# A change to a kernel

A Trainium2 kernel in raw Bass. Each change is traced through the code before it is run; then its result is given, and at the end why.

## The kernel

This version passes the check below. Parts that the changes do not touch are left out, as marked.

~~~python
from contextlib import ExitStack
import concourse.bass as bass
from concourse import mybir
F32 = mybir.dt.float32
F32R = mybir.dt.float32r
I32 = mybir.dt.int32
U32 = mybir.dt.uint32
ALU = mybir.AluOpType
ACT = mybir.ActivationFunctionType
AX = mybir.AxisListType
NB, NQ, D, DC, NK = 16, 64, 256, 192, 1601
NT = 8
KT = 13
NS = 23
KL = NK - 12 * 128
# ... lines 16 to 18 left out
    def at(self, event=None, by=1):
        self.n += by
        if event is not None:
            self.value[event] = self.n
        return self.h
    def __call__(self, event):
        return self.h, (self.value[event] if self.counted else 0)
    def now(self):
        return self.h, self.n
class Counted:
    def then_inc(self, sem, by):
        return self
class Counting:
    def wait_ge(self, sem, value):
        return None
# ... lines 34 to 43 left out
    def wait_ge(self, sem, value):
        if value > 0 and self.met.get(id(sem), 0) < value:
            self.met[id(sem)] = value
            self.e.wait_ge(sem, value)
# ... lines 48 to 62 left out
def flat(v):
    return v.rearrange("p a b -> p (a b)")
def mm(e, out, pairs, first=True, last=True):
    n = len(pairs)
    for i, (a, b) in enumerate(pairs):
        m = e.matmul(out, a, b, start=(first and i == 0), stop=(last and i == n - 1))
    return m
class Chip:
    def __init__(self, nc, d, out, ctx):
        self.nc, self.d, self.out, self.ctx, self.signals = nc, d, out, ctx, []
        self.ps = ctx.enter_context(nc.psum_tensor("ps", [128, 8, 512], F32))
# ... lines 74 to 76 left out
        self.hT = self.sb("hT", [128, 2, NT * 128])
        self.ident = self.sb("ident", [128, 128])
        self.small = self.sb("small", [128, 512])
        self.biasb, self.zeros = self.sb("biasb", [128, 256]), self.sb("zeros", [128, 256])
        cc = Carve(self.small)
        self.par, self.parq, self.mask1, self.fold = cc(128, 2), cc(128, 2), cc(128, 2), cc(128, 64)
        self.bq, self.bkc, self.bvc = cc(128, 2), cc(128, 2), cc(128, 2)
        self.eord = cc(128, 8)
        self.normw, self.qg, self.kg, self.b1c = cc(128, 2), cc(128, 8), cc(128, 8), cc(128, 8)
        self.tb1, self.tb2 = cc(128, 1)[0:64], cc(128, 2)
# ... lines 87 to 92 stand in the diff
        self.ys_d = nc.dram_tensor("sum_rows", (128 * 9, D), F32, kind="Internal").ap()
        self.in_x, self.in_const, self.in_wkv, self.in_wqo = self.sig("in_x"), self.sig("in_const"), self.sig("in_wkv"), self.sig("in_wqo")
        self.in_ctx, self.in_bias, self.zeroed = self.sig("in_ctx"), [self.sig(f"in_bias{i}") for i in range(3)], self.sig("zeroed")
        self.in_sa, self.in_ff, self.in_x1 = self.sig("in_sa"), self.sig("in_ff"), self.sig("in_x1")
        self.dv, self.ac, self.po = self.sig("dve_own"), self.sig("act_own"), self.sig("pool_own")
        self.var, self.root, self.normed = self.sig("var"), self.sig("root"), self.sig("normed")
        self.hT_turned, self.hT_act, self.hT_dve = self.sig("hT_turned"), self.sig("hT_act"), self.sig("hT_dve")
        self.biased, self.x_new = self.sig("biased"), self.sig("x_new")
        self.w_hi, self.w_lo = self.sig("w_hi"), self.sig("w_lo")
        self.split_hi, self.split_lo = self.sig("split_hi"), self.sig("split_lo")
        self.scored, self.maxed = self.sig("scored"), self.sig("maxed")
        self.exp_a, self.exp_b = self.sig("exp_a"), self.sig("exp_b")
        self.p_turned, self.p_hi, self.p_lo = self.sig("p_turned"), self.sig("p_hi"), self.sig("p_lo")
        self.summed, self.o_out, self.o_norm, self.o_turned = self.sig("summed"), self.sig("o_out"), self.sig("o_norm"), self.sig("o_turned")
        self.projected, self.a_out = self.sig("projected"), self.sig("a_out")
        self.q_made, self.q_hi, self.q_out, self.q_diag = self.sig("q_made"), self.sig("q_hi"), self.sig("q_out"), self.sig("q_diag")
    def sb(self, name, shape, dt=F32):
        return self.ctx.enter_context(self.nc.sbuf_tensor(name, shape, dt))
    def sig(self, name):
        self.signals.append(Signal(self.ctx.enter_context(self.nc.semaphore("s_" + name))))
        return self.signals[-1]
    def turn(self, e, out, v, k=128):
        return e.transpose(out, v, self.ident[0:k, 0:k])
def moments(c, e, w, tag, t):
# ... lines 117 to 122 stand in the diff
    w.wait_ge(*c.root(tag))
    e.reciprocal(c.rs, c.sd).then_inc(c.dv.at(), 1)
    if rms:
        w.wait_ge(*c.dv.now())
        e.tensor_tensor(c.ss2, c.rs, c.rs, ALU.mult).then_inc(c.dv.at(), 1)
        w.wait_ge(*c.dv.now())
        e.tensor_tensor(c.ss2, c.ss2, c.mv[:, :, 1], ALU.mult).then_inc(c.dv.at(), 1)
        w.wait_ge(*c.dv.now())
        e.tensor_scalar(c.ve, c.ss2, 1.1920929e-07, None, ALU.add).then_inc(c.var.at((tag, "rms")), 1)
        w.wait_ge(*c.root((tag, "rms")))
        e.reciprocal(c.ss2, c.sd).then_inc(c.dv.at(), 1)
        w.wait_ge(*c.dv.now())
        e.tensor_tensor(c.rs, c.rs, c.ss2, ALU.mult).then_inc(c.dv.at(), 1)
    w.wait_ge(*c.dv.now())
    for t in range(NT):
        e.tensor_scalar(c.h[:, t, :], c.x[:, t, :], c.mv[:, t, 0:1], c.rs[:, t:t + 1],
                        ALU.subtract, ALU.mult).then_inc(c.normed.at((tag, t)), 1)
def norm_act(c, e, w, tag, rms=False):
    w.wait_ge(*c.var(tag))
    e.activation(c.sd, c.ve, ACT.Sqrt).then_inc(c.root.at(tag), 1)
    if rms:
        w.wait_ge(*c.var((tag, "rms")))
        e.activation(c.sd, c.ve, ACT.Sqrt).then_inc(c.root.at((tag, "rms")), 1)
def turn_h_pe(c, e, w, tag, taken):
    n = 0
    for half in range(2):
# ... lines 149 to 157 left out
def take_h_act(c, e, w, tag):
    for n in range(4):
        half, k = n // 2, n % 2
        w.wait_ge(*c.hT_turned((tag, n)))
        e.copy(c.hT[:, k, 512 * half:512 * half + 512], c.ps[:, n % 2, :]).then_inc(c.hT_act.at((tag, n)), 1)
def latents(c, first):
    nc, d, ps, hT = c.nc, c.d, c.ps, c.hT
    arena0, arenaR0 = first
    ar, arr = Carve(arena0), Carve(arenaR0)
    c1h, c1l, c2 = [[arr(128, KT * 128) for _ in range(2)] for _ in range(3)]
    wh, wl = [{k: arr(128, 2, 256) for k in ("wk", "wv")} for _ in range(2)]
    mR, mT, onesR = arr(128, 128), [arr(128, 128) for _ in range(2)], arr(128, 128)
    W = {k: ar(128, 2, 256) for k in ("wq", "wk", "wv", "wo")}
    raw1, raw2 = [[ar(128, NK) for _ in range(2)] for _ in range(2)]
    K = [ar(128, KT * 128) for _ in range(2)]
    V = [ar(128, KT, 256) for _ in range(2)]
    P = [ar(128, 4, 512) for _ in range(3)]
    acc_d, acc_p = ar(128, 4, 128), ar(128, 4, 128)
    va, vb = ar(128, 128), ar(128, 256)
    qT = [ar(128, 2, 128) for _ in range(2)]
# ... lines 178 to 186 left out
    w_hi, w_lo = c.w_hi, c.w_lo
# ... lines 188 to 190 left out
    padded, in_ctx = c.sig("padded"), (c.in_ctx, c.sig("in_ctx_odd"))
# ... lines 192 to 200 left out
    def turns(r):
        return (r + 1) // 2 if r % 2 and 0 <= (r + 1) // 2 < N else None
    def asks(r):
        return (r + 5) // 8 if (r + 5) % 8 == 0 and 1 <= (r + 5) // 8 < NT else None
    def projects(r):
        return NT - 1 if r == LAST else (r - 9) // 8 if r >= 9 and r % 8 == 1 else None
    bank = {}
    def at(*use):
        if use not in bank:
            bank[use] = len(bank) % 8
        return bank[use]
# ... lines 212 to 245 left out
    def sp(e, w):
# ... lines 247 to 251 left out
        def load_raw(b):
            if b >= 2:
                w.wait_ge(*c.split_hi((x0, b - 2, 3)))
                w.wait_ge(*c.split_lo((x0, b - 2, 3)))
            e.dma_start(raw1[b % 2], d["ctxT"][b, 0:128, :]).then_inc(in_ctx[b % 2].at(None, 16), 16)
            e.dma_start(raw2[b % 2][0:64, :], d["ctxT"][b, 128:192, :]).then_inc(in_ctx[b % 2].at(None, 16), 16)
            e.dma_start(raw2[b % 2][64:128, :], d["ctxT"][b, 128:192, :]).then_inc(in_ctx[b % 2].at((x0, b), 16), 16)
# ... lines 259 to 269 left out
    def pe(e, w):
# ... lines 271 to 279 left out
        def keys(n, i):
            b, f, k = n // 2, slice(128 * (n % 2), 128 * (n % 2) + 128), columns(i)[0]
            H, L, h, l, m = wh["wk"], wl["wk"], c1h[b % 2], c1l[b % 2], c2[b % 2]
# ... lines 283 to 292 left out
        def vals(b, p):
            H, L, h, l, m = wh["wv"], wl["wv"], c1h[b % 2], c1l[b % 2], c2[b % 2]
# ... lines 295 to 316 left out
        def queries(tile):
            w.wait_ge(*c.hT_act((x0, 3)))
            w.wait_ge(*c.in_wqo("wo"))
            bk = take("q", tile)
            for g in range(2):
                a = mm(e, ps[:, bk, 128 * g:128 * g + 128],
                       [(W["wq"][:, k, 128 * g:128 * g + 128], hT[:, k, 128 * tile:128 * tile + 128]) for k in range(2)])
            a.then_inc(c.q_made.at((x0, tile)), 1)
            emptied[bk] = c.q_out((x0, tile))
# ... lines 326 to 381 left out
            mm(e, ps[:, bk, 0:256], [(aT[:, g, :], W["wo"][:, g, :]) for g in range(2)]).then_inc(c.projected.at((x0, tile)), 1)
# ... lines 383 to 408 left out
    def dve(e, w):
        def queries(tile):
            w.wait_ge(*c.q_made((x0, tile)))
            w.wait_ge(*c.in_const("small"))
            if tile >= 2:
                w.wait_ge(*c.q_diag((x0, 4 * tile - 5)))
            bk = at("q", tile)
            for g in range(2):
                e.tensor_scalar(qT[tile % 2][:, g, :], ps[:, bk, 128 * g:128 * g + 128], c.bq[:, g:g + 1], None,
                                ALU.add).then_inc(c.q_out.at((x0, tile) if g else None), 1)
# ... lines 419 to 500 left out
    def act(e, w):
        def split(b, i):
            k = slice(400 * i, 400 * i + 400 + (i == 3))
            w.wait_ge(*in_ctx[b % 2]((x0, b)))
            if b >= 2:
                w.wait_ge(*k_made((2 * b - 3, 3)))
                w.wait_ge(*v_made((b - 2, 6)))
            w.wait_ge(*padded("context"))
            e.copy(c1h[b % 2][:, k], raw1[b % 2][:, k]).then_inc(c.split_hi.at((x0, b, i, 1)), 1)
            e.copy(c2[b % 2][:, k], raw2[b % 2][:, k]).then_inc(c.split_hi.at((x0, b, i)), 1)
# ... lines 511 to 575 left out
    def pool(e, w):
        def split(b, i):
            k = slice(400 * i, 400 * i + 400 + (i == 3))
            w.wait_ge(*c.split_hi((x0, b, i, 1)))
            e.tensor_tensor(c1l[b % 2][:, k], raw1[b % 2][:, k], c1h[b % 2][:, k], ALU.subtract).then_inc(c.po.at(), 1)
            w.wait_ge(*c.split_hi((x0, b, i)))
            w.wait_ge(*c.po.now())
            lo = c2[b % 2][64:128, k]
            e.tensor_tensor(lo, raw2[b % 2][64:128, k], lo, ALU.subtract).then_inc(c.split_lo.at((x0, b, i)), 1)
            w.wait_ge(*c.split_lo((x0, b, i)))
        def blockdiag(n):
            b, g = n // 2, n % 2
            w.wait_ge(*c.q_out((x0, b // 2)))
            w.wait_ge(*c.in_const("small"))
            if n >= 3:
                w.wait_ge(*c.scored((x0, n - 3, 3)))
            q = qT[b // 2 % 2][:, g, 64 * (b % 2):64 * (b % 2) + 64]
            e.tensor_tensor(qd[n % 3], q.unsqueeze(1).broadcast_to([128, 2, 64]), c.parq.unsqueeze(2).broadcast_to([128, 2, 64]),
                            ALU.mult).then_inc(c.q_diag.at((x0, n)), 1)
# ... lines 595 to 610 left out
        def scale(n):
            w.wait_ge(*c.o_out((x0, 2 * n + 1)))
            if n:
                w.wait_ge(*c.o_norm((x0, n - 1)))
            e.tensor_tensor(oS, va, vb[:, 0:128], ALU.add).then_inc(c.po.at(), 1)
# ... lines 616 to 621 stand in the diff
            e.tensor_tensor(wl[k], W[k], wh[k], ALU.subtract).then_inc(w_lo.at(k), 1)
        for i in range(4):
            split(0, i)
        blockdiag(0)
        w.wait_ge(*c.in_bias[0]("in"))
        w.wait_ge(*c.normed((x0, NT - 1)))
        e.tensor_tensor(c.x[:, :, :], c.x[:, :, :], c.biasb[:, :].unsqueeze(1).broadcast_to([128, NT, D]),
                        ALU.add).then_inc(c.biased.at(x0), 1)
# ... lines 630 to 642 left out
    def ended(w):
        w.wait_ge(*c.projected((x0, NT - 1)))
        w.wait_ge(*c.dv(("moments", x0, NT - 1)))
        w.wait_ge(*c.exp_a((x0, N - 1, 3, 3)))
        w.wait_ge(*added_p((N - 1, 3)))
# ... lines 648 to 651 left out
def selfattn(c, m, ended):
    d, ps, psf, hT = c.d, c.ps, c.psf, c.hT
# ... lines 654 to 656 left out
    ar, ah = Carve(m.sa), Carve(flat(c.h[:, :, :]))
# ... lines 658 to 664 left out
    at = Carve(m.sat)
# ... lines 666 to 669 left out
    w_hi, w_lo, ones, h_hi, h_lo = c.w_hi, c.w_lo, c.sig("ones"), c.sig("h_hi"), c.sig("h_lo")
# ... lines 671 to 674 left out
    def bank(t, i):
# ... lines 676 to 678 left out
    def sp(e, w):
        ended(w)
        e.dma_start(caus, d["causal"]).then_inc(in_caus.at("in", 16), 16)
# ... lines 682 to 830 left out
        norm_dve(c, e, w, sa, rms=True)
        for half in range(2):
# ... lines 833 to 894 left out
        norm_act(c, e, w, sa, rms=True)
        for i, j in ((0, 1), (1, 0), (1, 1)):
            split_w(i, j)
        for half in range(2):
# ... lines 899 to 934 left out
    def over(w):
        w.wait_ge(*c.projected((sa, NT - 1)))
        w.wait_ge(*c.dv(("moments", sa, NT - 1)))
# ... lines 938 to 944 stand in the diff
    w1h, w1l = [arr(128, 2, 1024) for _ in range(2)]
    w2h, w2l = [arr(128, 8, 256) for _ in range(2)]
    gTh, gTl = [arr(128, 8, 1024) for _ in range(2)]
    gs = [m.ffg[:, 512 * i:512 * i + 512] for i in range(2)]
    ff = "ff"
    w_hi, w_lo = c.w_hi, c.w_lo
    up, gelu, g_hi, g_lo, down = c.sig("up"), c.sig("gelu"), c.sig("g_hi"), c.sig("g_lo"), c.sig("down")
    def sp(e, w):
        ended(w)
# ... lines 954 to 959 stand in the diff
        for n in range(16):
            half, f = n // 8, n % 8
            u, o, bank = slice(512 * half, 512 * half + 512), slice(128 * f, 128 * f + 128), 2 + n % 4
            w.wait_ge(*c.hT_dve((ff, 3)))
            w.wait_ge(*w_lo("w1"))
            if n >= 4:
                w.wait_ge(*gelu(n - 4))
            mm(e, ps[:, bank, :], [pair for k in range(2) for pair in (
                (w1h[:, k, o], hTh[:, k, u]), (w1h[:, k, o], hTl[:, k, u]), (w1l[:, k, o], hTh[:, k, u]))]).then_inc(up.at(n), 1)
        for t in range(NT):
            bank, o = 6 + t % 2, slice(128 * t, 128 * t + 128)
            w.wait_ge(*g_lo(7 if t < 4 else 15))
            w.wait_ge(*w_lo("w2"))
            if t >= 2:
# ... lines 974 to 979 stand in the diff
        for n in range(4):
            half, k = n // 2, n % 2
            u = slice(512 * half, 512 * half + 512)
            w.wait_ge(*c.hT_act((ff, n)))
            e.tensor_tensor(hTl[:, k, u], ps[:, n % 2, :], hTh[:, k, u], ALU.subtract).then_inc(c.hT_dve.at((ff, n)), 1)
        for n in range(16):
            half, f = n // 8, n % 8
            u = slice(512 * half, 512 * half + 512)
            w.wait_ge(*g_hi(n))
            e.tensor_tensor(gTl[:, f, u], gs[n % 2], gTh[:, f, u], ALU.subtract).then_inc(g_lo.at(n), 1)
        for t in range(NT):
            w.wait_ge(*down(t))
# ... lines 992 to 998 stand in the diff
        e.copy(w1h, m.fw1).then_inc(w_hi.at("w1"), 1)
        e.copy(w2h, m.fw2).then_inc(w_hi.at("w2"), 1)
        norm_act(c, e, w, ff)
        for n in range(4):
            half, k = n // 2, n % 2
            w.wait_ge(*c.hT_turned((ff, n)))
            e.copy(hTh[:, k, 512 * half:512 * half + 512], ps[:, n % 2, :]).then_inc(c.hT_act.at((ff, n)), 1)
        for n in range(16):
            half, f = n // 8, n % 8
            w.wait_ge(*up(n))
            if n >= 2:
                w.wait_ge(*g_lo(n - 2))
# ... lines 1011 to 1016 stand in the diff
            w.wait_ge(*w_hi(k))
            e.tensor_tensor(lo, v, hi, ALU.subtract).then_inc(w_lo.at(k), 1)
        w.wait_ge(*c.in_bias[1]("in"))
# ... lines 1020 to 1032 stand in the diff
    NP = H // 2
    NH = hpg * 64
    aw, ar, arr = Carve(m.wsb), Carve(m.arena), Carve(m.arenaR)
    raw2, P, rawn = aw(128, NK), aw(128, NK), aw(128, KT, 192)
    qT = [aw(128, G, 128) for _ in range(2)]
    qbd = [aw(128, H, 64) for _ in range(2)]
    oBA, oM = aw(128, G, 2, 128), ar(128, G, 128)
    On = [ar(128, 192) for _ in range(2)]
    Ol = ar(128, 192)
# ... lines 1042 to 1058 stand in the diff
        m = n - 2
        return (m // NP // 2, m % NP) if m >= 0 and m // NP % 2 == 1 else None
    def projects(n):
        m = n - 3
        return m // NP // 2 if m >= 0 and m % NP == NP - 1 and m // NP % 2 == 1 else None
# ... lines 1064 to 1122 stand in the diff
            p.then_inc(c.p_turned.at((x1, n, g)), 1)
            taken[bank] = c.p_lo((x1, n, g))
        def scores(n, i):
            b, j = n // NP, n % NP
            a = b % 2
            u = 400 if i < 3 else 402
# ... lines 1129 to 1134 stand in the diff
            w.wait_ge(*c2_lo((b, i)))
            o = ps[:, i, 0:u]
            e.matmul(o, qh[:, 0, q], c1h[a][:, k], start=True, stop=False)
            e.matmul(o, qh[:, 0, q], c1l[a][:, k], start=False, stop=False)
            e.matmul(o, ql[:, 0, q], c1h[a][:, k], start=False, stop=False)
            e.matmul(o, qh[:, 1, q], c2[a][:, k], start=False, stop=False)
            e.matmul(o, ql[:, 1, q], c2[a][:, k], start=False, stop=True).then_inc(c.scored.at((x1, n, i)), 1)
        def values(n, part):
# ... lines 1143 to 1150 stand in the diff
                e.matmul(o, PTh[:, t, :], v[:, t, 0:386], start=(t == 0), stop=False)
                e.matmul(o[:, 0:256], PTl[:, t, :], v[:, t, 0:256], start=False, stop=False)
            if part == 2:
                t = KT - 1
                e.matmul(o[:, 0:256], PTl[0:KL, t, :], v[0:KL, t, 0:256], start=False, stop=False)
                e.matmul(o, PTh[0:KL, t, :], v[0:KL, t, 0:386], start=False, stop=True).then_inc(c.summed.at((x1, n)), 1)
        def turn(n):
            w.wait_ge(*c.o_norm((x1, n)))
            w.wait_ge(*bank7[0])
            c.turn(e, ps[:, 7, 0:128], On[n % 2][:, 0:128])
            c.turn(e, ps[:, 7, 128:256], On[n % 2][:, 64:192]).then_inc(c.o_turned.at((x1, n)), 1)
            bank7[0] = o_take(n)
        def head_values(tile, g):
            w.wait_ge(*o_take((2 * tile + 1) * NP + g))
            w.wait_ge(*bank7[0])
            pairs = [(W["wv"][:, g, 0, :], oBA[:, g, 0, :]), (W["wv"][:, g, 1, :], oBA[:, g, 1, :]), (W["wv"][:, g, 2, :], oM[:, g, :])]
            mm(e, ps[:, 7, 0:128], pairs).then_inc(va_made.at((tile, g)), 1)
            bank7[0] = c.a_out((x1, tile, g))
        def project(tile):
            w.wait_ge(*c.a_out((x1, tile, G - 1)))
# ... lines 1171 to 1181 stand in the diff
                project(projects(n))
            if asks(n) is not None:
                queries(asks(n))
# ... lines 1185 to 1196 left out
            if n >= 2:
                turn(n - 2)
            if 1 <= n <= N:
# ... lines 1200 to 1205 stand in the diff
                absorb(b + 1, j)
# ... lines 1207 to 1227 stand in the diff
            w.wait_ge(*c.p_hi((x1, n, g)))
            e.tensor_tensor(lo, ps[0:k, 4 + g % 2, 0:u], hi, ALU.subtract).then_inc(c.p_lo.at((x1, n, g)), 1)
        def maximum(n, i):
            w.wait_ge(*c.scored((x1, n, i)))
# ... lines 1232 to 1234 left out
        def values(n):
# ... lines 1236 to 1243 left out
            e.scalar_tensor_tensor(On[n % 2], o[:, 0:192], r, Ol, ALU.mult, ALU.add).then_inc(c.o_norm.at((x1, n)), 1)
        def turn(n):
            b, j = n // NP, n % NP
            k = slice(64 * (b % 2), 64 * (b % 2) + 64)
            w.wait_ge(*c.o_turned((x1, n)))
            if b >= 2:
                w.wait_ge(*va_made((b // 2 - 1, j)))
            e.tensor_copy(oBA[:, j, :, k], ps[:, 7, 64:192].rearrange("p (a q) -> p a q", a=2)).then_inc(o_take.at(), 1)
            e.tensor_copy(oM[0:64, j, k], ps[0:64, 7, 0:64]).then_inc(o_take.at(), 1)
            e.tensor_copy(oM[64:128, j, k], ps[64:128, 7, 192:256]).then_inc(o_take.at(n), 1)
        def project(tile):
            w.wait_ge(*c.projected((x1, tile)))
            w.wait_ge(*c.biased(x1))
# ... lines 1257 to 1280 stand in the diff
            if n < N:
                maximum(n, 0)
# ... lines 1283 to 1286 left out
            if n < N:
                maximum(n, 2)
# ... lines 1289 to 1317 stand in the diff
            if n:
                w.wait_ge(*c.summed((x1, n - 1)))
            e.copy(flat(PTh[0:k, 4 * g:4 * g + u // 128, :]), ps[0:k, 4 + g % 2, 0:u]).then_inc(c.p_hi.at((x1, n, g)), 1)
        def head_values(tile, g):
            w.wait_ge(*va_made((tile, g)))
# ... lines 1323 to 1335 stand in the diff
                p_high(n - 1, 0)
                p_high(n - 1, 1)
                p_high(n - 1, 2)
                p_high(n - 1, 3)
            if n < N:
# ... lines 1341 to 1343 left out
                else:
                    w.wait_ge(*c.split_lo((x1, 0, 3)))
                    w.wait_ge(*c.split_hi((x1, 0, 3)))
                e.activation(P[:, 0:1200].rearrange("p (a b) -> p a b", b=400), ps[:, 0:3, 0:400], ACT.Exp,
# ... lines 1348 to 1374 stand in the diff
            if b >= 2:
                w.wait_ge(*c.summed((x1, (b - 1) * NP - 1)))
            t0, t1 = (0, 4, 7, 10)[i], (4, 7, 10, 12)[i]
            for k, t in [(128, slice(t0, t1))] + ([(KL, slice(12, 13))] if i == 3 else []):
                e.tensor_copy(o[0:k, t, 0:192], rawn[0:k, t, :]).then_inc(c.po.at(), 1)
# ... lines 1380 to 1408 stand in the diff
    ar = Carve(m.third)
# ... lines 1410 to 1439 left out
    def taken(n):
# ... lines 1441 to 1458 left out
    def sp(e, w):
        ended(w)
        for dst, k in ((tk, "t_k"), (tv, "t_v"), (tq, "t_q")):
            e.dma_start(dst, d[k]).then_inc(in_t.at(k, 16), 16)
        for dst, k in ((W1T, "t_W1T"), (W2T[0:64], "t_W2T"), (W2, "t_W2")):
            e.dma_start(dst, d[k]).then_inc(in_p.at(k, 16), 16)
        w.wait_ge(*c.zeroed("rows"))
        for dst, k in ((m.sgu, "m_sgu"), (m.sdn, "m_sdn"), (m.rw, "m_rw"), (c.zeros[:, 0:137], "mc2"), (m.mc, "mc")):
            e.dma_start(dst, d[k]).then_inc(m.in_shared.at(k, 16), 16)
        for i in range(8):
            e.dma_start(m.gu[:, 3072 * i:3072 * i + 3072], d["m_gu"][i].rearrange("p a b -> p (a b)")).then_inc(m.in_gu.at(i, 16), 16)
    def pe(e, w):
# ... lines 1471 to 1532 left out
        def second(t):
# ... lines 1534 to 1753 left out
    def over(w):
        w.wait_ge(*turned(NT - 1))
        w.wait_ge(*c.dv(("moments", tt, NT - 1)))
        w.wait_ge(*acted(NB))
        w.wait_ge(*ans(NB - 1))
    return pe, dve, act, pool, sp, over
def moe(c, m, ended):
    d, ps, hT, x = c.d, c.ps, c.hT, c.x
    gu, dn, sgu, sdn, rw = m.gu, m.dn, m.sgu, m.sdn, m.rw
    ar = Carve(m.rest)
# ... lines 1764 to 1798 left out
    def sp(e, w):
# ... lines 1800 to 1805 left out
        for half in range(2):
# ... lines 1807 to 1810 left out
    def pe(e, w):
# ... lines 1812 to 1865 left out
        def down(i):
            bank = (5, 7)[i % 2]
# ... lines 1868 to 1913 left out
    def dve(e, w):
# ... lines 1915 to 1949 left out
        def down(i):
            w.wait_ge(*y_made(i))
            if i >= 2:
                w.wait_ge(*added(i - 2))
            e.tensor_scalar(yS[i % 2], ps[:, (5, 7)[i % 2], 0:256], gate[:, i:i + 1], None, ALU.mult).then_inc(y_out.at(i), 1)
# ... lines 1955 to 1961 left out
        L = ps[:, 6, 0:64].rearrange("p (t e) -> p t e", e=8)
# ... lines 1963 to 2045 left out
        e.tensor_scalar(itu, texp[0:1, :], 7.0, 3072.0, ALU.min, ALU.mult).then_inc(routing.at("up"), 1)
        e.tensor_scalar(itd, texp[0:1, :], 7.0, 1536.0, ALU.min, ALU.mult).then_inc(routing.at("down"), 1)
# ... lines 2048 to 2094 left out
        for half in range(2):
# ... lines 2096 to 2132 left out
class Memory:
    pass
def program(nc, d, out):
    ctx = ExitStack()
    with ctx:
        c, m = Chip(nc, d, out, ctx), Memory()
        with ExitStack() as first:
            arenaR0 = first.enter_context(nc.sbuf_tensor("arenaR0", [128, 12600], F32R))
            arena0 = first.enter_context(nc.sbuf_tensor("arena0", [128, 28000], F32))
        second = ExitStack()
        m.wsb = second.enter_context(nc.sbuf_tensor("wsb", [128, 9216], F32))
# ... lines 2144 to 2146 left out
        with ExitStack() as sa_ctx:
# ... lines 2148 to 2150 left out
            m.sat = sa_ctx.enter_context(nc.sbuf_tensor("sat", [128, 7168], F32))
        wx = Carve(second.enter_context(nc.sbuf_tensor("wx", [128, 5184], F32)))
        m.X1 = dict(wq=wx(128, 2, 512), wk=wx(128, 4, 256), wv=wx(128, 4, 3, 128), wo=wx(128, 4, 256))
# ... lines 2154 to 2161 stand in the diff
        m.sgu, m.sdn, m.rw, m.mc = cs(128, 2, 512), cs(128, 2, 256), cs(128, 2, 8), cs(128, 328 + NS)
        with ExitStack() as third:
            m.third = third.enter_context(nc.sbuf_tensor("third", [128, 17400], F32))
        m.dn = c.sb("dn", [128, 8 * 1536])
        m.rest = c.sb("rest", [128, 6800])
        m.irest = c.sb("irest", [128, 72], I32)
# ... lines 2168 to 2175 stand in the diff
            x0_pe(e, w)
            sa_pe(e, w)
            ff_pe(e, w)
# ... lines 2179 to 2235 left out
def layout(np, i):
# ... lines 2237 to 2251 left out
    def col(v, n):
# ... lines 2253 to 2285 left out
    first, second = wv[:, 0::2], wv[:, 1::2]
# ... lines 2287 to 2319 left out
~~~

## The check

Each version is built for the chip and then run in the instruction-level simulator with its race detector on. The run must end, and the outputs must be finite and agree with the reference within bounds. A version can fail by a data race, a semaphore race, a deadlock, NaN or inf, wrong values, a read of memory that it has not written, or a refusal by the build. The simulator fills memory that was never written with NaN and refuses most reads of bytes that still belong to an earlier tile. The race detector takes semaphore waits and drains, with what follows from them, as order. Queue order serves between TensorE's matmuls and transposes, except in the row-tile case below; on another engine it does not order a compute instruction's write after an earlier compute instruction's read, whatever the distance. It also counts as data races, when nothing orders them, two engines on one PSUM bank and 32-partition quadrant, reads included; two matmuls from different row tiles of one tiling mode into one bank and quadrant; and two Pool instructions in which different Q7 cores both read or both write the same 16 partitions, the cores being counted from each operand's start partition. A wait on an engine's compute instruction covers its earlier compute instructions. Most reads of SBUF or PSUM bytes last written under another tensor's name are refused, padding included.

## Change 1, to the kernel above

~~~diff
--- before.py
+++ after.py
@@ -87,6 +87,7 @@
         self.lng, self.lnb = cc(128, 2), cc(128, 2)
         self.n_const = cc.off
         self.st, self.mv = cc(128, NT, 6), cc(128, NT, 2)
+        self.half = cc(128, 1)
         self.ve, self.sd, self.rs = cc(128, NT), cc(128, NT), cc(128, NT)
         self.ss2 = cc(128, NT)
         self.xs_d = nc.dram_tensor("h_rows", (128 * 9, D), F32, kind="Internal").ap()
@@ -117,6 +118,26 @@
     e.bn_stats(c.st[:, t, :], c.x[:, t, :]).then_inc(c.dv.at(), 1)
     w.wait_ge(*c.dv.now())
     e.bn_aggr(c.mv[:, t, :], c.st[:, t, :]).then_inc(c.dv.at(("moments", tag, t)), 1)
+def root_pool(c, e, w, tag, t):
+    ve, rs, s = c.ve[:, t:t + 1], c.rs[:, t:t + 1], c.ss2[:, t:t + 1]
+    w.wait_ge(*c.dv(("moments", tag, t)))
+    e.tensor_scalar(ve, c.mv[:, t, 1:2], 1e-5, None, ALU.add).then_inc(c.po.at(), 1)
+    w.wait_ge(*c.po.now())
+    w.wait_ge(*c.po("half"))
+    e.tensor_tensor(rs, ve, c.half, ALU.pow).then_inc(c.po.at(), 1)
+    w.wait_ge(*c.po.now())
+    e.tensor_tensor(s, ve, rs, ALU.mult).then_inc(c.po.at(), 1)
+    w.wait_ge(*c.po.now())
+    e.tensor_tensor(s, s, rs, ALU.mult).then_inc(c.po.at(), 1)
+    w.wait_ge(*c.po.now())
+    e.tensor_scalar(s, s, -0.5, 1.5, ALU.mult, ALU.add).then_inc(c.po.at(), 1)
+    w.wait_ge(*c.po.now())
+    e.tensor_tensor(rs, rs, s, ALU.mult).then_inc(c.po.at(("rooted", tag, t)), 1)
+    w.wait_ge(*c.po.now())
+def norm_tile(c, e, w, tag, t):
+    w.wait_ge(*c.po(("rooted", tag, t)))
+    e.tensor_scalar(c.h[:, t, :], c.x[:, t, :], c.mv[:, t, 0:1], c.rs[:, t:t + 1],
+                    ALU.subtract, ALU.mult).then_inc(c.normed.at((tag, t)), 1)
 def norm_dve(c, e, w, tag, rms=False):
     w.wait_ge(*c.dv.now())
     e.tensor_scalar(c.ve, c.mv[:, :, 1], 1e-5, None, ALU.add).then_inc(c.var.at(tag), 1)
@@ -616,6 +637,7 @@
             w.wait_ge(*c.po.now())
             w.wait_ge(*c.dv(("inverted", n)))
             e.tensor_tensor(oS, oS, rS, ALU.mult).then_inc(c.po.at(("scaled", n)), 1)
+        e.memset(c.half, -0.5).then_inc(c.po.at("half"), 1)
         e.memset(c.zeros[:, :], 0.0).then_inc(c.po.at("zeros"), 1)
         for k in ("wk", "wv"):
             w.wait_ge(*w_hi(k))
@@ -938,7 +960,7 @@
         w.wait_ge(*c.a_out((sa, NT - 1)))
         w.wait_ge(*q_unit(NT - 1))
     return pe, dve, act, pool, sp, over
-def ffn(c, m, ended):
+def ffn(c, m, ended, then):
     d, ps = c.d, c.ps
     arr = Carve(m.ffa)
     hTh, hTl = [arr(128, 2, 1024) for _ in range(2)]
@@ -954,6 +976,7 @@
         for k in ("wq", "wk", "wv", "wo"):
             e.dma_start(m.X1[k], d["x1_" + k]).then_inc(c.in_x1.at(k, 16), 16)
         e.dma_start(c.biasb[:, :], d["f_b2"].partition_broadcast(128)).then_inc(c.in_bias[1].at("in", 16), 16)
+        then.sp(e, w)
     def pe(e, w):
         ended(w)
         turn_h_pe(c, e, w, ff, c.hT_dve)
@@ -974,6 +997,7 @@
                 w.wait_ge(*c.x_new((ff, t - 2)))
             mm(e, ps[:, bank, 0:256], [pair for f in range(8) for pair in (
                 (gTh[:, f, o], w2h[:, f, :]), (gTh[:, f, o], w2l[:, f, :]), (gTl[:, f, o], w2h[:, f, :]))]).then_inc(down.at(t), 1)
+            then.pe(e, w, t)
     def dve(e, w):
         ended(w)
         norm_dve(c, e, w, ff)
@@ -992,7 +1016,8 @@
             w.wait_ge(*c.biased(ff))
             e.tensor_tensor(c.x[:, t, :], ps[:, 6 + t % 2, 0:256], c.x[:, t, :], ALU.add).then_inc(c.x_new.at((ff, t)), 1)
             w.wait_ge(*c.x_new((ff, t)))
-            moments(c, e, w, ff, t)
+            moments(c, e, w, "into x1", t)
+            then.dve(e, w, t)
     def act(e, w):
         ended(w)
         w.wait_ge(*c.in_ff("f_w2"))
@@ -1011,6 +1036,7 @@
             e.activation(gs[n % 2], ps[:, 2 + n % 4, :], ACT.Gelu, bias=c.b1c[:, f:f + 1]).then_inc(gelu.at(n), 1)
             w.wait_ge(*gelu(n))
             e.copy(gTh[:, f, 512 * half:512 * half + 512], gs[n % 2]).then_inc(g_hi.at(n), 1)
+        then.act(e, w)
     def pool(e, w):
         ended(w)
         for k, v, hi, lo in (("w1", m.fw1, w1h, w1l), ("w2", m.fw2, w2h, w2l)):
@@ -1020,13 +1046,14 @@
         w.wait_ge(*c.normed((ff, NT - 1)))
         e.tensor_tensor(c.x[:, :, :], c.x[:, :, :], c.biasb[:, :].unsqueeze(1).broadcast_to([128, NT, D]),
                         ALU.add).then_inc(c.biased.at(ff), 1)
-    def over(w):
-        w.wait_ge(*down(NT - 1))
-        w.wait_ge(*c.dv(("moments", ff, NT - 1)))
-        w.wait_ge(*g_hi(15))
-        w.wait_ge(*c.biased(ff))
-    return pe, dve, act, pool, sp, over
-def xattn(c, m, ended):
+        for t in range(NT):
+            then.pool(e, w, t)
+    def split(w):
+        w.wait_ge(*w_lo("w2"))
+    def upped(w):
+        w.wait_ge(*up(15))
+    return pe, dve, act, pool, sp, split, upped
+def xattn(c, m, ahead, sa_ended, w_split, up_ended):
     d, ps, hT, W = c.d, c.ps, c.hT, m.X1
     G, hpg = 4, 2
     H = G * hpg
@@ -1042,17 +1069,24 @@
     aT = ar(128, G, 128)
     mx4, mx = [ar(128, 4) for _ in range(2)], [ar(128, 1) for _ in range(2)]
     rc = [ar(128, 1) for _ in range(2)]
-    c1h, c1l, c2 = [[arr(128, NK + 1) for _ in range(2)] for _ in range(3)]
+    c1h, c1l, c2 = [[arr(128, NK + 1)] for _ in range(3)]
+    qh, ql = [arr(128, 2, H * 64) for _ in range(2)]
+    for v in (c1h, c1l, c2):
+        v.append(arr(128, NK + 1))
     cN = [arr(128, KT, 386) for _ in range(2)]
     PTh, PTl = [arr(128, KT, 128) for _ in range(2)]
-    qh, ql = [arr(128, 2, H * 64) for _ in range(2)]
-    x1 = "x1"
+    rawB = ar(128, NK)
+    x1, into = "x1", "into x1"
     N = NP * NB
     in_cn, c2_lo, cn_made = c.sig("in_cn"), c.sig("c2_lo"), c.sig("cn_made")
     absorbed, qa_hi, qa_lo = c.sig("absorbed"), c.sig("qa_hi"), c.sig("qa_lo")
     o_take, va_made = c.sig("o_take"), c.sig("va_made")
     def raw1(b):
-        return flat(c.h[:, :, :])[:, 0:NK] if b else P
+        return rawB if b else P
+    def q_bank(tile):
+        return 7 if tile else 1
+    def a_bank(b, g):
+        return 7 if b else 2 + g
     def piece(i):
         return slice(400 * i, 400 * i + 400 + (i == 3))
     def has_values(n):
@@ -1064,59 +1098,79 @@
     def asks(n):
         b = n // NP + 1
         return b // 2 if n % NP == 0 and b < NB and b % 2 == 0 else None
+    def turns(n):
+        return (n + 5) // 8 if (n + 5) % 8 == 0 and 1 <= (n + 5) // 8 < NT else None
+    def load_raw(e, w, b):
+        if b:
+            w.wait_ge(*c.split_hi((x1, b - 1, 3)))
+            w.wait_ge(*c.split_lo((x1, b - 1, 3)))
+            w.wait_ge(*c2_lo((b - 1, 3)))
+        e.dma_start(raw1(b), d["ctxT"][b, 0:128, :]).then_inc(c.in_ctx.at(None, 16), 16)
+        e.dma_start(raw2[0:64, :], d["ctxT"][b, 128:192, :]).then_inc(c.in_ctx.at(None, 16), 16)
+        e.dma_start(raw2[64:128, :], d["ctxT"][b, 128:192, :]).then_inc(c.in_ctx.at((x1, b), 16), 16)
+    def load_cn(e, w, b):
+        if b:
+            w.wait_ge(*cn_made((b - 1, 3)))
+        else:
+            w_split(w)
+        e.dma_start(rawn[:, 0:12, :], d["ctx"][b, 0:1536, :].rearrange("(t p) c -> p t c", p=128)).then_inc(in_cn.at(None, 16), 16)
+        e.dma_start(rawn[0:KL, 12, :], d["ctx"][b, 1536:NK, :]).then_inc(in_cn.at(b, 16), 16)
+    def sp_ahead(e, w):
+        sa_ended(w)
+        load_raw(e, w, 0)
+        load_cn(e, w, 0)
     def sp(e, w):
-        ended(w)
+        w.wait_ge(*c.biased("ff"))
         e.dma_start(c.biasb[:, :], d["x1_bo"].partition_broadcast(128)).then_inc(c.in_bias[2].at("in", 16), 16)
-        def load_raw(b):
-            if b:
-                w.wait_ge(*c.split_hi((x1, b - 1, 3)))
-                w.wait_ge(*c.split_lo((x1, b - 1, 3)))
-                w.wait_ge(*c2_lo((b - 1, 3)))
-            e.dma_start(raw1(b), d["ctxT"][b, 0:128, :]).then_inc(c.in_ctx.at(None, 16), 16)
-            e.dma_start(raw2[0:64, :], d["ctxT"][b, 128:192, :]).then_inc(c.in_ctx.at(None, 16), 16)
-            e.dma_start(raw2[64:128, :], d["ctxT"][b, 128:192, :]).then_inc(c.in_ctx.at((x1, b), 16), 16)
-        def load_cn(b):
-            if b:
-                w.wait_ge(*cn_made((b - 1, 3)))
-            else:
-                w.wait_ge(*c.dv("x1 pads"))
-            e.dma_start(rawn[:, 0:12, :], d["ctx"][b, 0:1536, :].rearrange("(t p) c -> p t c", p=128)).then_inc(in_cn.at(None, 16), 16)
-            e.dma_start(rawn[0:KL, 12, :], d["ctx"][b, 1536:NK, :]).then_inc(in_cn.at(b, 16), 16)
-        load_raw(0)
-        load_cn(0)
-        w.wait_ge(*c.hT_act((x1, 3)))
-        load_raw(1)
-        load_cn(1)
-        for b in range(2, NB):
-            load_raw(b)
-            load_cn(b)
+        for b in range(1, NB):
+            load_raw(e, w, b)
+            load_cn(e, w, b)
+    def queries_pe(e, w, tile):
+        w.wait_ge(*c.hT_act((x1, tile)))
+        w.wait_ge(*c.in_x1("wo"))
+        for g in range(G):
+            p = mm(e, ps[:, q_bank(tile), 128 * g:128 * g + 128],
+                   [(W["wq"][:, k, 128 * g:128 * g + 128], hT[:, k, 128 * tile:128 * tile + 128]) for k in range(2)])
+        p.then_inc(c.q_made.at((x1, tile)), 1)
+    def absorb_pe(e, w, b, g):
+        qs = flat(qbd[b % 2][:, g * hpg:(g + 1) * hpg, :])
+        w.wait_ge(*c.q_diag((x1, b)))
+        w.wait_ge(*c.in_x1("wo"))
+        for part in range(2):
+            p = e.matmul(ps[:, a_bank(b, g), NH * part:NH * part + NH], W["wk"][:, g, 128 * part:128 * part + 128], qs, start=True, stop=True)
+        p.then_inc(absorbed.at((b, g)), 1)
+    def turn_tile_pe(e, w, tile):
+        w.wait_ge(*c.normed((into, tile)))
+        for k in range(2):
+            p = c.turn(e, ps[:, 7 if tile else 0, 128 * k:128 * k + 128], c.h[:, tile, 128 * k:128 * k + 128])
+        p.then_inc(c.hT_turned.at((x1, tile)), 1)
+    def pe_ahead(e, w, t):
+        if t == 2:
+            turn_tile_pe(e, w, 0)
+        if t == 3:
+            queries_pe(e, w, 0)
+        if t == 5:
+            for g in range(G):
+                absorb_pe(e, w, 0, g)
     def pe(e, w):
-        bank7 = [None]
-        taken = {4: None, 5: None}
+        bank7 = [c.x_new(("ff", NT - 1))]
+        taken = {4: qa_lo((0, 2)), 5: qa_lo((0, 3))}
+        def turn_tile(tile):
+            w.wait_ge(*bank7[0])
+            turn_tile_pe(e, w, tile)
+            bank7[0] = c.hT_act((x1, tile))
         def queries(tile):
-            w.wait_ge(*c.hT_act((x1, 3)))
-            w.wait_ge(*c.in_x1("wo"))
-            if bank7[0] is not None:
-                w.wait_ge(*bank7[0])
-            for g in range(G):
-                p = mm(e, ps[:, 7, 128 * g:128 * g + 128],
-                       [(W["wq"][:, k, 128 * g:128 * g + 128], hT[:, k, 128 * tile:128 * tile + 128]) for k in range(2)])
-            p.then_inc(c.q_made.at((x1, tile)), 1)
+            w.wait_ge(*bank7[0])
+            queries_pe(e, w, tile)
             bank7[0] = c.q_out((x1, tile))
         def absorb(b, g):
-            qs = flat(qbd[b % 2][:, g * hpg:(g + 1) * hpg, :])
-            w.wait_ge(*c.q_diag((x1, b)))
-            w.wait_ge(*c.in_x1("wo"))
             w.wait_ge(*bank7[0])
-            for part in range(2):
-                p = e.matmul(ps[:, 7, NH * part:NH * part + NH], W["wk"][:, g, 128 * part:128 * part + 128], qs, start=True, stop=True)
-            p.then_inc(absorbed.at((b, g)), 1)
+            absorb_pe(e, w, b, g)
             bank7[0] = qa_lo((b, g))
         def turn_p(n, g):
             bank = 4 + g % 2
             w.wait_ge(*c.exp_b((x1, n)))
-            if taken[bank] is not None:
-                w.wait_ge(*taken[bank])
+            w.wait_ge(*taken[bank])
             for t in range(4 * g, min(4 * g + 4, KT)):
                 k = 128 if t < 12 else KL
                 p = c.turn(e, ps[0:k, bank, 128 * (t % 4):128 * (t % 4) + 128], P[:, 128 * t:128 * t + k])
@@ -1129,6 +1183,8 @@
             q, k = slice(128 * j, 128 * j + 128), slice(400 * i, 400 * i + u)
             if n:
                 w.wait_ge(*(c.exp_a if i < 3 else c.exp_b)((x1, n - 1)))
+            else:
+                w.wait_ge(*(c.hT_act((x1, 0)), c.q_out((x1, 0)), qa_lo((0, 0)), qa_lo((0, 1)))[i])
             w.wait_ge(*qa_lo((b, j)))
             w.wait_ge(*c.split_hi((x1, b, i)))
             w.wait_ge(*c.split_lo((x1, b, i)))
@@ -1143,8 +1199,7 @@
             o, v = ps[:, 6, 0:386], cN[n // NP % 2]
             if part == 0:
                 w.wait_ge(*c.p_lo((x1, n, 3)))
-                if n:
-                    w.wait_ge(*c.o_norm((x1, n - 1)))
+                w.wait_ge(*(c.o_norm((x1, n - 1)) if n else c.x_new(("ff", NT - 2))))
                 w.wait_ge(*cn_made((n // NP, 3)))
                 w.wait_ge(*c.dv("x1 pads"))
             for t in range(4 * part, 4 * part + 4):
@@ -1171,11 +1226,6 @@
             w.wait_ge(*bank7[0])
             mm(e, ps[:, 7, 0:256], [(aT[:, g, :], W["wo"][:, g, :]) for g in range(G)]).then_inc(c.projected.at((x1, tile)), 1)
             bank7[0] = c.x_new((x1, tile))
-        ended(w)
-        turn_h_pe(c, e, w, x1, c.hT_act)
-        queries(0)
-        for g in range(G):
-            absorb(0, g)
         for n in range(N + 2):
             b, j = n // NP, n % NP
             if projects(n) is not None:
@@ -1200,6 +1250,8 @@
                 values(n - 1, 0)
             if has_values(n):
                 head_values(*has_values(n))
+            if turns(n) is not None:
+                turn_tile(turns(n))
             if 1 <= n <= N:
                 values(n - 1, 1)
             if n < N and b + 1 < NB:
@@ -1207,21 +1259,37 @@
             if 1 <= n <= N:
                 values(n - 1, 2)
         project(NT - 1)
+    def split_low(e, w, b, i):
+        a, k = b % 2, piece(i)
+        w.wait_ge(*c.split_hi((x1, b, i)))
+        e.tensor_tensor(c2[a][64:128, k], raw2[64:128, k], c2[a][64:128, k], ALU.subtract).then_inc(c2_lo.at((b, i)), 1)
+    def queries_dve(e, w, tile):
+        w.wait_ge(*c.q_made((x1, tile)))
+        if tile >= 2:
+            w.wait_ge(*c.q_diag((x1, 2 * tile - 3)))
+        e.tensor_copy(qT[tile % 2], ps[:, q_bank(tile), 0:128 * G].rearrange("p (g n) -> p g n", n=128)).then_inc(c.q_out.at((x1, tile)), 1)
+    def absorb_dve(e, w, b, g):
+        k = slice(g * NH, (g + 1) * NH)
+        w.wait_ge(*qa_hi((b, g)))
+        e.tensor_tensor(ql[:, :, k], ps[:, a_bank(b, g), 0:2 * NH].rearrange("p (a c) -> p a c", c=NH), qh[:, :, k],
+                        ALU.subtract).then_inc(qa_lo.at((b, g)), 1)
+    def context_pads(e, a):
+        for v in (c1h, c1l, c2):
+            e.memset(v[a][:, NK:NK + 1].bitcast(F32), 0.0).then_inc(c.dv.at(("context pads", a)), 1)
+    def dve_ahead(e, w, t):
+        if t == 0:
+            up_ended(w)
+            context_pads(e, 0)
+        else:
+            norm_tile(c, e, w, into, t - 1)
+        if t in (1, 2, 4, 5):
+            split_low(e, w, 0, (1, 2, 4, 5).index(t))
+        if t == 3:
+            queries_dve(e, w, 0)
+        if t == 6:
+            for g in range(G):
+                absorb_dve(e, w, 0, g)
     def dve(e, w):
-        def split_low(b, i):
-            a, k = b % 2, piece(i)
-            w.wait_ge(*c.split_hi((x1, b, i)))
-            e.tensor_tensor(c2[a][64:128, k], raw2[64:128, k], c2[a][64:128, k], ALU.subtract).then_inc(c2_lo.at((b, i)), 1)
-        def queries(tile):
-            w.wait_ge(*c.q_made((x1, tile)))
-            if tile >= 2:
-                w.wait_ge(*c.q_diag((x1, 2 * tile - 3)))
-            e.tensor_copy(qT[tile % 2], ps[:, 7, 0:128 * G].rearrange("p (g n) -> p g n", n=128)).then_inc(c.q_out.at((x1, tile)), 1)
-        def absorb(b, g):
-            k = slice(g * NH, (g + 1) * NH)
-            w.wait_ge(*qa_hi((b, g)))
-            e.tensor_tensor(ql[:, :, k], ps[:, 7, 0:2 * NH].rearrange("p (a c) -> p a c", c=NH), qh[:, :, k],
-                            ALU.subtract).then_inc(qa_lo.at((b, g)), 1)
         def p_low(n, g):
             k, u = (128, 512) if g < 3 else (KL, 128)
             hi, lo = [flat(v[0:k, 4 * g:4 * g + u // 128, :]) for v in (PTh, PTl)]
@@ -1257,24 +1325,16 @@
             e.tensor_tensor(c.x[:, tile, :], ps[:, 7, 0:256], c.x[:, tile, :], ALU.add).then_inc(c.x_new.at((x1, tile)), 1)
             w.wait_ge(*c.x_new((x1, tile)))
             moments(c, e, w, x1, tile)
-        ended(w)
         for a in range(2):
             for col, v in ((192, 1.0), (193, 0.0)):
-                e.memset(cN[a][:, :, col:col + 1].bitcast(F32), v).then_inc(c.dv.at(), 1)
-            for v in (c1h, c1l, c2):
-                e.memset(v[a][:, NK:NK + 1].bitcast(F32), 0.0).then_inc(c.dv.at("x1 pads"), 1)
-        norm_dve(c, e, w, x1)
-        for i in range(4):
-            split_low(0, i)
-        queries(0)
-        for g in range(G):
-            absorb(0, g)
+                e.memset(cN[a][:, :, col:col + 1].bitcast(F32), v).then_inc(c.dv.at("x1 pads"), 1)
+        context_pads(e, 1)
         for n in range(N + 2):
             b, j = n // NP, n % NP
             if projects(n) is not None:
                 project(projects(n))
             if asks(n) is not None:
-                queries(asks(n))
+                queries_dve(e, w, asks(n))
             if 1 <= n <= N:
                 p_low(n - 1, 0)
                 p_low(n - 1, 1)
@@ -1289,29 +1349,41 @@
                 maximum(n, 3)
                 w.wait_ge(*c.dv.now())
                 e.tensor_reduce(mx[n % 2], mx4[n % 2], AX.X, ALU.max, negate=True).then_inc(c.maxed.at((x1, n)), 1)
+            if n == 0:
+                norm_tile(c, e, w, into, NT - 1)
             if n >= 2:
                 turn(n - 2)
             if n < N and b + 1 < NB:
-                split_low(b + 1, j)
-                absorb(b + 1, j)
+                split_low(e, w, b + 1, j)
+                absorb_dve(e, w, b + 1, j)
             if 1 <= n <= N:
                 values(n - 1)
         project(NT - 1)
+    def split_act(e, w, b, i):
+        a, k = b % 2, piece(i)
+        w.wait_ge(*c.in_ctx((x1, b)))
+        if b >= 2:
+            w.wait_ge(*c.scored((x1, (b - 1) * NP - 1, 3)))
+        w.wait_ge(*c.dv(("context pads", a)))
+        e.copy(c1h[a][:, k], raw1(b)[:, k]).then_inc(c.split_hi.at((x1, b, i, 1)), 1)
+        e.copy(c2[a][:, k], raw2[:, k]).then_inc(c.split_hi.at((x1, b, i)), 1)
+    def absorb_act(e, w, b, g):
+        k = slice(g * NH, (g + 1) * NH)
+        w.wait_ge(*absorbed((b, g)))
+        if b:
+            w.wait_ge(*c.scored((x1, (b - 1) * NP + g, 3)))
+        e.copy(qh[:, :, k], ps[:, a_bank(b, g), 0:2 * NH].rearrange("p (a c) -> p a c", c=NH)).then_inc(qa_hi.at((b, g)), 1)
+    def take_tile(e, w, tile):
+        w.wait_ge(*c.hT_turned((x1, tile)))
+        e.copy(hT[:, :, 128 * tile:128 * tile + 128], ps[:, 7 if tile else 0, 0:256].rearrange("p (k n) -> p k n", k=2)
+               ).then_inc(c.hT_act.at((x1, tile)), 1)
+    def act_ahead(e, w):
+        for i in range(4):
+            split_act(e, w, 0, i)
+        take_tile(e, w, 0)
+        for g in range(G):
+            absorb_act(e, w, 0, g)
     def act(e, w):
-        def split(b, i):
-            a, k = b % 2, piece(i)
-            w.wait_ge(*c.in_ctx((x1, b)))
-            if b >= 2:
-                w.wait_ge(*c.scored((x1, (b - 1) * NP - 1, 3)))
-            w.wait_ge(*c.dv("x1 pads"))
-            e.copy(c1h[a][:, k], raw1(b)[:, k]).then_inc(c.split_hi.at((x1, b, i, 1)), 1)
-            e.copy(c2[a][:, k], raw2[:, k]).then_inc(c.split_hi.at((x1, b, i)), 1)
-        def absorb(b, g):
-            k = slice(g * NH, (g + 1) * NH)
-            w.wait_ge(*absorbed((b, g)))
-            if b:
-                w.wait_ge(*c.scored((x1, (b - 1) * NP + g, 3)))
-            e.copy(qh[:, :, k], ps[:, 7, 0:2 * NH].rearrange("p (a c) -> p a c", c=NH)).then_inc(qa_hi.at((b, g)), 1)
         def p_high(n, g):
             k, u = (128, 512) if g < 3 else (KL, 128)
             w.wait_ge(*c.p_turned((x1, n, g)))
@@ -1323,13 +1395,6 @@
             if tile:
                 w.wait_ge(*c.projected((x1, tile - 1)))
             e.copy(aT[:, g, :], ps[:, 7, 0:128]).then_inc(c.a_out.at((x1, tile, g)), 1)
-        ended(w)
-        norm_act(c, e, w, x1)
-        for i in range(4):
-            split(0, i)
-        take_h_act(c, e, w, x1)
-        for g in range(G):
-            absorb(0, g)
         for n in range(N + 2):
             b, j = n // NP, n % NP
             if 1 <= n <= N:
@@ -1348,27 +1413,35 @@
                              bias=mx[n % 2]).then_inc(c.exp_a.at((x1, n)), 1)
                 e.activation(P[:, 1200:NK], ps[:, 3, 0:401], ACT.Exp, bias=mx[n % 2]).then_inc(c.exp_b.at((x1, n)), 1)
                 if b + 1 < NB:
-                    split(b + 1, j)
+                    split_act(e, w, b + 1, j)
             if has_values(n):
                 head_values(*has_values(n))
+            if turns(n) is not None:
+                take_tile(e, w, turns(n))
             if n < N and b + 1 < NB:
-                absorb(b + 1, j)
+                absorb_act(e, w, b + 1, j)
+    def split_pool(e, w, b, i):
+        a, k = b % 2, piece(i)
+        w.wait_ge(*c.split_hi((x1, b, i, 1)))
+        e.tensor_tensor(c1l[a][:, k], raw1(b)[:, k], c1h[a][:, k], ALU.subtract).then_inc(c.split_lo.at((x1, b, i)), 1)
+    def blockdiag(e, w, b):
+        i = b % 2
+        v = qT[b // 2 % 2][:, :, 64 * i:64 * i + 64]
+        w.wait_ge(*c.q_out((x1, b // 2)))
+        if b >= 2:
+            w.wait_ge(*absorbed((b - 2, G - 1)))
+        w.wait_ge(*c.in_const("small"))
+        for g in range(G):
+            a = e.tensor_tensor(qbd[i][:, g * hpg:(g + 1) * hpg, :], v[:, g, :].unsqueeze(1).broadcast_to([128, hpg, 64]),
+                                c.mask1.unsqueeze(2).broadcast_to([128, hpg, 64]), ALU.mult)
+            a.then_inc(c.q_diag.at((x1, b) if g == G - 1 else None), 1)
+    def pool_ahead(e, w, t):
+        root_pool(c, e, w, into, t)
+        if t in (0, 1, 4, 5):
+            split_pool(e, w, 0, (0, 1, 4, 5).index(t))
+        if t == 3:
+            blockdiag(e, w, 0)
     def pool(e, w):
-        def split(b, i):
-            a, k = b % 2, piece(i)
-            w.wait_ge(*c.split_hi((x1, b, i, 1)))
-            e.tensor_tensor(c1l[a][:, k], raw1(b)[:, k], c1h[a][:, k], ALU.subtract).then_inc(c.split_lo.at((x1, b, i)), 1)
-        def blockdiag(b):
-            i = b % 2
-            v = qT[b // 2 % 2][:, :, 64 * i:64 * i + 64]
-            w.wait_ge(*c.q_out((x1, b // 2)))
-            if b >= 2:
-                w.wait_ge(*absorbed((b - 2, G - 1)))
-            w.wait_ge(*c.in_const("small"))
-            for g in range(G):
-                a = e.tensor_tensor(qbd[i][:, g * hpg:(g + 1) * hpg, :], v[:, g, :].unsqueeze(1).broadcast_to([128, hpg, 64]),
-                                    c.mask1.unsqueeze(2).broadcast_to([128, hpg, 64]), ALU.mult)
-                a.then_inc(c.q_diag.at((x1, b) if g == G - 1 else None), 1)
         def split_keys(b, i):
             o = cN[b % 2]
             w.wait_ge(*in_cn(b))
@@ -1380,29 +1453,25 @@
                 w.wait_ge(*c.po.now())
                 a = e.tensor_tensor(o[0:k, t, 194:386], rawn[0:k, t, :], o[0:k, t, 0:192], ALU.subtract)
                 a.then_inc(cn_made.at((b, i)), 1)
-        ended(w)
         for i in range(4):
-            split(0, i)
-        blockdiag(0)
+            split_keys(0, i)
         w.wait_ge(*c.in_bias[2]("in"))
-        w.wait_ge(*c.normed((x1, NT - 1)))
+        w.wait_ge(*c.normed((into, NT - 1)))
         e.tensor_tensor(c.x[:, :, :], c.x[:, :, :], c.biasb[:, :].unsqueeze(1).broadcast_to([128, NT, D]),
                         ALU.add).then_inc(c.biased.at(x1), 1)
         for n in range(N):
             b, j = n // NP, n % NP
             if j == 0 and b + 1 < NB:
-                blockdiag(b + 1)
-            if n == 0:
-                for i in range(4):
-                    split_keys(0, i)
+                blockdiag(e, w, b + 1)
             if b + 1 < NB:
-                split(b + 1, j)
+                split_pool(e, w, b + 1, j)
                 split_keys(b + 1, j)
     def over(w):
         w.wait_ge(*c.projected((x1, NT - 1)))
         w.wait_ge(*c.dv(("moments", x1, NT - 1)))
         w.wait_ge(*c.a_out((x1, NT - 1, G - 1)))
         w.wait_ge(*cn_made((NB - 1, 3)))
+    ahead.pe, ahead.dve, ahead.act, ahead.pool, ahead.sp = pe_ahead, dve_ahead, act_ahead, pool_ahead, sp_ahead
     return pe, dve, act, pool, sp, over
 def memory(c, m, ended):
     d, ps, hT = c.d, c.ps, c.hT
@@ -2154,8 +2223,8 @@
         with ExitStack() as ff_ctx:
             m.ffa = ff_ctx.enter_context(nc.sbuf_tensor("ffa", [128, 28672], F32R))
             m.ffg = ff_ctx.enter_context(nc.sbuf_tensor("ffg", [128, 1024], F32))
-        m.arena = second.enter_context(nc.sbuf_tensor("arena", [128, 2400], F32))
         m.arenaR = second.enter_context(nc.sbuf_tensor("arenaR", [128, 27080], F32R))
+        m.arena = second.enter_context(nc.sbuf_tensor("arena", [128, 2400 + NK], F32))
         second.close()
         m.gu = c.sb("gu", [128, 8 * 3072])
         cs = Carve(c.sb("cs", [128, 1880 + NS]))
@@ -2168,8 +2237,9 @@
         m.in_shared, m.in_gu, m.stored = c.sig("in_shared"), c.sig("in_gu"), c.sig("stored")
         x0_pe, x0_dve, x0_act, x0_pool, x0_sp, x0_over, ctx_done = latents(c, (arena0, arenaR0))
         sa_pe, sa_dve, sa_act, sa_pool, sa_sp, sa_over = selfattn(c, m, x0_over)
-        ff_pe, ff_dve, ff_act, ff_pool, ff_sp, ff_over = ffn(c, m, sa_over)
-        x1_pe, x1_dve, x1_act, x1_pool, x1_sp, x1_over = xattn(c, m, ff_over)
+        ahead = Memory()
+        ff_pe, ff_dve, ff_act, ff_pool, ff_sp, ff_split, ff_upped = ffn(c, m, sa_over, ahead)
+        x1_pe, x1_dve, x1_act, x1_pool, x1_sp, x1_over = xattn(c, m, ahead, sa_over, ff_split, ff_upped)
         tt_pe, tt_dve, tt_act, tt_pool, tt_sp, tt_over = memory(c, m, x1_over)
         mo_pe, mo_dve, mo_act, mo_pool, mo_sp = moe(c, m, tt_over)
         def tensor(e, w):
~~~

### Trace

1. The hunks, in order.
 - `Chip`: `c.half`, one column of `small`, after `n_const`.
 - `root_pool` and `norm_tile`: per-tile 1/sqrt on Pool through `c.ve`, `c.rs`, `c.ss2`, `c.po`; DVE writes `c.h`.
 - `latents` pool: memset of `half`.
 - `ffn`: takes `then`, calls its five hooks, tags moments "into x1", and returns `split` and `upped` instead of `over`.
 - `xattn` layout: `qh`/`ql` move behind the first `c1h/c1l/c2`; `rawB` replaces `c.h` as raw buffer.
 - `xattn` work: first load, tile turn (bank 0), query (bank 1) and absorb (banks 2 to 5) move into the ff loop; later tiles turn one at a time in bank 7.
 - `program`: `arenaR` before `arena`, which grows by `NK`; new wiring.

2. Space. Stack peak: wsb 9216 + wx 5184 + arenaR 27080 + arena 4001 = 45481 words, 181924 bytes. The unchanged later phase holds gu 24576 + cs 1903 + dn 12288 + rest 6800 + irest 72 = 45639 words, 182556 bytes, over the same common tensors. The printed peak is therefore 632 bytes below one that already fitted. Lines 2144 to 2146 are left out.

3. Overlay. `arenaR` starts where `ffa` did. In `ffa`: hTh/hTl 0..4096, w1h/w1l to 8192, w2h/w2l to 12288, gTh to 20480, gTl to 28672, then ffg to 29696. In `arenaR`: c1h[0], c1l[0], c2[0] to 4806, qh to 5830, ql to 6854, second copies to 11660, cN to 21696, PTh/PTl to 25024. Does an early write hit live ff data? The early ones end at 6854, inside hTh, hTl, w1h, w1l. Their last readers are the up matmuls. DVE runs `up_ended(w)` before `context_pads(e, 0)`, Act waits `("context pads", a)`, and Pool and DVE follow `split_hi`.

4. Late writes. `context_pads(e, 1)` and the cN memsets come after DVE waited `down(7)`. Pool `split_keys(0, i)` writes cN[0] over w2l and gTh with `ended` removed; Pool has just run `root_pool` for t=7, whose wait on moments 7 follows `down(7)`. PTh writes follow `p_turned`, a PE instruction after all downs.

5. `rawB`. Arena items before it: oM 512, On 384, Ol 192, aT 512, mx4 8, mx 2, rc 2, so offset 1612. Relative to ffa this is 28692, inside `ffg`. Could the DMA of b=1 overwrite `gs` still being read? `load_raw` waits `c2_lo((0, 3))`, a DVE instruction at t=5 behind every `gTl` subtraction, and `split_hi((x1, 0, 3))`, behind every gelu and copy on Act. Both readers are covered.

6. Early DMAs into wsb. raw2 and P occupy 0..3202, rawn 3202..5698, qT 5698..6722. raw2 and P load after `sa_ended`; rawn also waits `w_lo("w2")`, which covers every Pool split of fw1 and fw2. Where `m.fw1` and `m.fw2` lie is left out, so whether raw2/P can touch them is not settled here. qT and qbd are written after `down(3)`, itself after `w_lo("w2")`.

7. The loop by hand.
 - t=0: DVE does moments 0, waits up(15), writes pads. Pool roots 0, then waits `split_hi(0,0,1)`, which Act issues after its gelu loop.
 - t=1: DVE norms tile 0 and does `split_low` 0.
 - t=2: PE turns tile 0 into bank 0.
 - t=3: PE waits `hT_act((x1,0))`, which Act raises after four splits; DVE takes q; Pool makes blockdiag 0 after root 3.
 - t=5: PE absorbs into banks 2 to 5 after `q_diag`.
 - t=6: DVE subtracts, after `qa_hi`.
 - t=7: DVE norms tile 6.

 Is there a cycle? PE at t=5 needs only DVE and Pool t=3. DVE at t=6 needs down(6), issued after the absorbs. Pool at t=5 needs Act split 3, which needs pads alone. None appears. `norm_tile` 7 at n=0 follows maxima that need `scored(0)`; scores need nothing from Pool main. Pool's `normed((into, 7))` is then met.

8. PSUM in the loop. Banks 0 and 1 were read by Act and DVE for ff tiles; PE waited `hT_dve((ff, 3))`. Banks 2 to 5 held up 12 to 15; PE from t=4 waits `g_lo(15)`, which follows gelu 15. In the main part, scores(0) take banks 0 to 3 behind `hT_act`, `q_out`, `qa_lo((0, 0))`, `qa_lo((0, 1))`; bank 4 and 5 behind `qa_lo((0, 2))`, `qa_lo((0, 3))`; bank 6 behind `x_new(("ff", 6))`; bank 7 behind `x_new(("ff", 7))`. This satisfies the Trainium skill's PSUM page rule to guard by bank and quadrant.

9. Tile turns. `turns(n)` gives n=3→1, 11→2, 51→7; `asks(n)` gives 4→1, 12→2, 52→7. At n=3 PE order is turn, values, head, tile turn, absorb; Act takes the tile before `absorb_act`. Bank 7 passes by `hT_act((x1, tile))`, and queries wait for the same event. `c.h` stays intact until n=51 because `rawB` replaced it.

10. Statistics. `mv[:, 0]` is rewritten by project(0) at n=10; DVE has by then waited `biased(x1)`, which follows every `norm_tile`. That wait also separates norm reads of `rs` and `x` from later writes. Pool's writes of `ve` and `rs` follow `normed((ff, 7))`. `half` is set in `latents` under `po("half")`. Each dependent Pool step has `w.wait_ge(*c.po.now())`, as the GPSIMD page asks across cores; all start at partition 0.

11. Arithmetic. rs = ve^-0.5, s = ve·rs², then 1.5 − 0.5s, then rs·s: one Newton step toward 1/sqrt(var + 1e-5), matching `norm_dve` without rms. `ALU.pow` in a Pool `tensor_tensor` is the new operand form; the Trainium skill does not say whether it is accepted. Operands are fp32 SBUF columns, so the GPSIMD ban on PSUM is not touched.

12. Semaphores. The first `in_ctx` DMAs come after `sa_ended`, with older waits finished, and consumers wait the full total. `in_cn` for b=1 waits `cn_made((0, 3))`. `biasb` is reloaded only after `biased("ff")`. The old tag `("moments", ff, ...)` had only the removed `over` as printed reader.

13. Weighing. No printed line yields a fault. The riskiest new access is the early split into c1h[0] over hTh, closed by `up_ended(w)` before `context_pads(e, 0)`. Open risks are `pow` on Pool and the unseen place of fw1 in wsb. The forecast is a pass.

Verdict before the run: it passes the check (chance of passing: 79 in 100).

### Result

The version passed the check.

## Why change 1 passed

A near version deadlocked:

~~~text
DeadlockException: Deadlock detected!
simulate(): machine quiescent with 63 timeline(s) still parked — deadlock:
  core 0 I-19349: parked on SemWait { wait: SyncWait { sync_type: semaphore, id: 114, ant_name: Some("s_pool_own"), wait_mode: sem_ge_imm, wait_value: Some(136), wait_reg: None }, receive_overhead_ns: 7 }
  core 0 I-24716: parked on SemWait { wait: SyncWait { sync_type: semaphore, id: 118, ant_name: Some("s_hT_turned"), wait_mode: sem_ge_imm, wait_value: Some(13), wait_reg: None }, receive_overhead_ns: 8 }
[cut]
~~~

From that version to this one:

~~~diff
--- before.py
+++ after.py
@@ -1017,5 +1017,5 @@
             e.tensor_tensor(c.x[:, t, :], ps[:, 6 + t % 2, 0:256], c.x[:, t, :], ALU.add).then_inc(c.x_new.at((ff, t)), 1)
             w.wait_ge(*c.x_new((ff, t)))
-            moments(c, e, w, "x1", t)
+            moments(c, e, w, "into x1", t)
             then.dve(e, w, t)
     def act(e, w):
@@ -1077,5 +1077,5 @@
     PTh, PTl = [arr(128, KT, 128) for _ in range(2)]
     rawB = ar(128, NK)
-    x1 = "x1"
+    x1, into = "x1", "into x1"
     N = NP * NB
     in_cn, c2_lo, cn_made = c.sig("in_cn"), c.sig("c2_lo"), c.sig("cn_made")
@@ -1141,5 +1141,5 @@
         p.then_inc(absorbed.at((b, g)), 1)
     def turn_tile_pe(e, w, tile):
-        w.wait_ge(*c.normed((x1, tile)))
+        w.wait_ge(*c.normed((into, tile)))
         for k in range(2):
             p = c.turn(e, ps[:, 7 if tile else 0, 128 * k:128 * k + 128], c.h[:, tile, 128 * k:128 * k + 128])
@@ -1282,5 +1282,5 @@
             context_pads(e, 0)
         else:
-            norm_tile(c, e, w, x1, t - 1)
+            norm_tile(c, e, w, into, t - 1)
         if t in (1, 2, 4, 5):
             split_low(e, w, 0, (1, 2, 4, 5).index(t))
@@ -1351,5 +1351,5 @@
                 e.tensor_reduce(mx[n % 2], mx4[n % 2], AX.X, ALU.max, negate=True).then_inc(c.maxed.at((x1, n)), 1)
             if n == 0:
-                norm_tile(c, e, w, x1, NT - 1)
+                norm_tile(c, e, w, into, NT - 1)
             if n >= 2:
                 turn(n - 2)
@@ -1437,5 +1437,5 @@
             a.then_inc(c.q_diag.at((x1, b) if g == G - 1 else None), 1)
     def pool_ahead(e, w, t):
-        root_pool(c, e, w, x1, t)
+        root_pool(c, e, w, into, t)
         if t in (0, 1, 4, 5):
             split_pool(e, w, 0, (0, 1, 4, 5).index(t))
@@ -1457,5 +1457,5 @@
             split_keys(0, i)
         w.wait_ge(*c.in_bias[2]("in"))
-        w.wait_ge(*c.normed((x1, NT - 1)))
+        w.wait_ge(*c.normed((into, NT - 1)))
         e.tensor_tensor(c.x[:, :, :], c.x[:, :, :], c.biasb[:, :].unsqueeze(1).broadcast_to([128, NT, D]),
                         ALU.add).then_inc(c.biased.at(x1), 1)
~~~

The pass turns on event names. `at` does `self.value[event] = self.n`, so a reused event keeps its last count.

The new DVE loop calls `moments(c, e, w, "into x1", t)`, while `project` still calls `moments(c, e, w, x1, tile)`. `root_pool` waits on `c.dv(("moments", tag, t))` with `tag` equal to `into`, so it gets the count made in the ff loop.

The near version used "x1" in both places. Pool's first `root_pool` wait then resolved to the moments of `project(0)`, reached at n=10. DVE gets there only past `norm_tile`, which waits for Pool's `("rooted", tag, t)`: a cycle.

The message fits. `s_hT_turned` at 13 is three earlier phases of four turns plus `turn_tile_pe` of tile 0, so I-24716 is likely `take_tile` on Act. That turn needs `normed` of tile 0. I-19349, on `s_pool_own` at 136, is likely DVE's first `norm_tile`; the message names no engine, and 136 cannot be recounted from the printed lines.

The deciding rule comes from the code: one event name, one final count.

On a chip. No chip run of this version is shown, and a pass in the simulator leaves that open.

The trace in hindsight. The forecast was right. Step 7 decided it: its loop has no cycle if `root_pool` waits for the ff-loop moments. That premise was never tested against `self.value[event] = self.n`. Step 12 looked only at the abandoned `("moments", ff, ...)` tag, never at a clash between the new tag and the one in `project`.

Step 7 is false in "Act split 3, which needs pads alone": `split_act` also waits `c.in_ctx((x1, b))`. No cycle follows, since that load needs only `sa_ended`. Step 9 also lists a head in the PE order at n=3, but `has_values(3)` is None, so no `head_values` runs there; nothing else in the step rests on it.

The recounted space, offset and loop numbers agree. Steps 2 and 6 left lines unseen, and step 11 left `pow` open; the pass settles these for the build and simulator only.

To carry over. When a step that records named events is moved into an earlier phase, check that its event name is not recorded again later: here the table keeps the last count, and an early wait on a reused name closes a cycle.
